# A change to a kernel

A Trainium2 kernel in Tile. Each change is traced through the code before it is run; then its result is given, and at the end why.

## The reference

~~~python
import numpy as np
import jax
import jax.numpy as jnp
def _softmax(x, axis=-1):
    return jax.nn.softmax(x, axis=axis)
def _gelu(x):
    return jax.nn.gelu(x, approximate=True)
def _silu(x):
    return jax.nn.silu(x)
def _sigmoid(x):
    return jax.nn.sigmoid(x)
def _layernorm(x, axis=-1, eps=1e-05):
    m = jnp.mean(x, axis=axis, keepdims=True)
    v = jnp.var(x, axis=axis, keepdims=True)
    return (x - m) / jnp.sqrt(v + eps)
def _scatter_add(tgt, idx, src, axis=0):
    return tgt.at[idx].add(src)
def _segment_sum(src, seg, n):
    return jax.ops.segment_sum(src, seg, n)
kernel_name = 'mk_adaln_d1_jaxref_r4_bd6188'
def setup_inputs(seed: int=0):
    np.random.seed(seed)
    _w = jnp.asarray
    def _L0_attn_setup():
        import jax, jax.numpy as jnp
        import numpy as np
        D_MODEL = 256
        N_HEADS = 16
        SEQ_LEN = 512
        BATCH = 4
        D_HEAD = D_MODEL // N_HEADS
        key = jax.random.key(seed)
        ks = jax.random.split(key, 5)
        s = 1.0 / np.sqrt(D_MODEL)
        x = jax.random.normal(ks[0], (BATCH, SEQ_LEN, D_MODEL), dtype=jnp.float32)
        W_qkv = jax.random.uniform(ks[1], (3 * D_MODEL, D_MODEL), jnp.float32, -s, s)
        b_qkv = jax.random.uniform(ks[2], (3 * D_MODEL,), jnp.float32, -s, s)
        W_o = jax.random.uniform(ks[3], (D_MODEL, D_MODEL), jnp.float32, -s, s)
        b_o = jax.random.uniform(ks[4], (D_MODEL,), jnp.float32, -s, s)
        return {'x': x, 'W_qkv': W_qkv, 'b_qkv': b_qkv, 'W_o': W_o, 'b_o': b_o}
    _L0_attn_in = _L0_attn_setup()
    def _L0_ffn_setup():
        import jax, jax.numpy as jnp
        import numpy as np
        D_MODEL, D_FF, N_EXPERTS, TOP_K = (256, 512, 8, 2)
        B, S = (2, 512)
        key = jax.random.key(seed)
        k1, k2, k3, k4 = jax.random.split(key, 4)
        scale = 0.02
        return {'x': jax.random.normal(k1, (B, S, D_MODEL), dtype=jnp.float32), 'gate_w': jax.random.normal(k2, (D_MODEL, N_EXPERTS), dtype=jnp.float32) * scale, 'w1': jax.random.normal(k3, (N_EXPERTS, D_MODEL, D_FF), dtype=jnp.float32) * scale, 'w2': jax.random.normal(k4, (N_EXPERTS, D_FF, D_MODEL), dtype=jnp.float32) * scale}
    _L0_ffn_in = _L0_ffn_setup()
    _L0_c = _w((lambda *s: np.random.randn(*s).astype(np.float32) * 0.05)(4, 256))
    _L0_wmod = _w((lambda *s: np.random.randn(*s).astype(np.float32) * 0.05)(256, 6 * 256) * 256 ** (-0.5))
    _d = {'L0_attn_x': _L0_attn_in['x'], 'L0_attn_W_qkv': _L0_attn_in['W_qkv'], 'L0_attn_b_qkv': _L0_attn_in['b_qkv'], 'L0_attn_W_o': _L0_attn_in['W_o'], 'L0_attn_b_o': _L0_attn_in['b_o'], 'L0_ffn_gate_w': _L0_ffn_in['gate_w'], 'L0_ffn_w1': _L0_ffn_in['w1'], 'L0_ffn_w2': _L0_ffn_in['w2'], 'L0_c': _L0_c, 'L0_wmod': _L0_wmod}
    _x0 = _d['L0_attn_x']
    _d['L0_attn_x'] = jax.random.normal(jax.random.fold_in(jax.random.key(seed), 1), (4, 1024, 256), dtype=_x0.dtype)
    del _x0
    return _d
def reference(L0_attn_x, L0_attn_W_qkv, L0_attn_b_qkv, L0_attn_W_o, L0_attn_b_o, L0_ffn_gate_w, L0_ffn_w1, L0_ffn_w2, L0_c, L0_wmod):
    def _L0_attn_ref(x, W_qkv, b_qkv, W_o, b_o):
        import jax, jax.numpy as jnp
        import numpy as np
        D_MODEL = 256
        N_HEADS = 16
        SEQ_LEN = 512
        BATCH = 4
        D_HEAD = D_MODEL // N_HEADS
        b, t, d = x.shape
        qkv = x @ W_qkv.T + b_qkv
        qkv = qkv.reshape(b, t, 3, N_HEADS, D_HEAD)
        Q, K, V = jnp.moveaxis(qkv, 2, 0)
        Q = Q.transpose(0, 2, 1, 3)
        K = K.transpose(0, 2, 1, 3)
        V = V.transpose(0, 2, 1, 3)
        scores = jnp.einsum('bhqd,bhkd->bhqk', Q, K) / np.sqrt(D_HEAD)
        causal = jnp.triu(jnp.full((t, t), -jnp.inf, dtype=scores.dtype), k=1)
        attn = jax.nn.softmax(scores + causal, axis=-1)
        O = jnp.einsum('bhqk,bhkd->bhqd', attn, V)
        O = O.transpose(0, 2, 1, 3).reshape(b, t, d)
        return O @ W_o.T + b_o
    def _L0_ffn_ref(x, gate_w, w1, w2):
        import jax, jax.numpy as jnp
        import numpy as np
        D_MODEL, D_FF, N_EXPERTS, TOP_K = (256, 512, 8, 2)
        B, S = (2, 512)
        router_logits = jnp.einsum('bsd,de->bse', x, gate_w)
        top_logits, top_idx = jax.lax.top_k(router_logits, TOP_K)
        top_w = jax.nn.softmax(top_logits, axis=-1)
        combine = jnp.sum(jax.nn.one_hot(top_idx, N_EXPERTS, dtype=x.dtype) * top_w[..., None], axis=-2)
        h = jax.nn.silu(jnp.einsum('bsd,edf->ebsf', x, w1))
        y = jnp.einsum('ebsf,efd->ebsd', h, w2)
        out = jnp.einsum('ebsd,bse->bsd', y, combine)
        return out
    x = L0_attn_x
    mod = (_silu(L0_c) @ L0_wmod).reshape(L0_c.shape[0], 6, 1, -1)
    sa, ca, ga, sb, cb, gb = (mod[:, 0], mod[:, 1], mod[:, 2], mod[:, 3], mod[:, 4], mod[:, 5])
    ga = (2 * (ga >= 0) - 1) * jnp.maximum(jnp.abs(ga), 0.25)
    gb = (2 * (gb >= 0) - 1) * jnp.maximum(jnp.abs(gb), 0.25)
    h = _layernorm(x, axis=-1) * (1 + ca) + sa
    x = x + ga * _L0_attn_ref(h, L0_attn_W_qkv, L0_attn_b_qkv, L0_attn_W_o, L0_attn_b_o)
    h = _layernorm(x, axis=-1) * (1 + cb) + sb
    x = x + gb * _L0_ffn_ref(h, L0_ffn_gate_w, L0_ffn_w1, L0_ffn_w2)
    return x
_drawn_inputs = setup_inputs
def setup_inputs(seed=0):
    import zlib
    import numpy as np
    out = dict(_drawn_inputs(seed))
    spreads = {}
    factors = {'L0_attn_W_qkv': 7.467,
     'L0_attn_b_qkv': 8.0,
     'L0_attn_W_o': 5.903,
     'L0_attn_b_o': 21.513,
     'L0_ffn_gate_w': 4.912,
     'L0_ffn_w1': 4.274,
     'L0_ffn_w2': 4.233,
     'L0_c': 3.062,
     'L0_wmod': 3.011}
    for name, (base, spread) in spreads.items():
        noise = np.random.default_rng([zlib.crc32(name.encode()), seed]).standard_normal(out[name].shape)
        drawn = base * np.exp(spread * noise) if base else spread * noise
        out[name] = jnp.asarray(drawn.astype(out[name].dtype))
    for name, factor in factors.items():
        out[name] = (out[name] * factor).astype(out[name].dtype)
    return out
~~~

## The kernel

This version passes the check below. Parts that the changes do not touch are left out, as marked.

~~~python
from collections import deque
from contextlib import ExitStack
import concourse.bass as bass
import concourse.tile as tile
from concourse import mybir
from concourse.masks import make_identity
from concourse._compat import with_exitstack
F32 = mybir.dt.float32
I32 = mybir.dt.int32
BF16 = mybir.dt.bfloat16
AF = mybir.ActivationFunctionType
ALU = mybir.AluOpType
AX = mybir.AxisListType
PSUM = bass.MemoryType.PSUM
DRAM = bass.MemoryType.DRAM
P = 128
D = 256
NDC = D // P
H = 16
DH = D // H
HW = 32
NQD = H * HW // P
E = 8
FF = 512
NFC = FF // P
BLK = 256
RW = D + 3
EPS = 1e-5
MASKED = -(2.0**127)
SCALE = 1.0 / DH**0.5
def layer_norm_pieces(nc, pool, x_b, eps, tag):
# ... lines 32 to 34 left out
    def stats(t):
        st = pool.tile([P, 6], F32, tag=f"st{tag}", name=f"st{tag}")
# ... lines 37 to 60 left out
    nc.scalar.activation(out, ps, AF.Identity, bias=bias, scale=scale)
# ... lines 62 to 79 left out
):
    nc = tc.nc
    B, T, _ = x.shape
    NT = T // P
    NH = T // 512
    NTOK = B * T
# ... lines 86 to 88 left out
    NB = NFULL + NHALF
    EARLY = -(-(2 * (NTOK - T) - E * (BLK - 1)) // BLK)
    ROWS = NTOK + BLK
    JUNK = E * ROWS
    const = ctx.enter_context(tc.tile_pool(name="const", bufs=1))
    xpool = ctx.enter_context(tc.tile_pool(name="xpool", bufs=1))
    dram = ctx.enter_context(tc.tile_pool(name="dram", bufs=1, space=DRAM))
    slots = dram.tile([JUNK + BLK, RW], F32, name="slots")
    blank = dram.tile([BLK, RW], F32, name="blank")
    mods = dram.tile([B, 4, D], F32, name="mods")
    def ctile(shape, name, dtype=F32):
        return const.tile(shape, dtype, tag=name, name=name)
# ... lines 101 to 110 left out
    for j in range(4):
        nc.gpsimd.affine_select(
            out=extra, in_=extra, compare_op=ALU.not_equal, fill=-1.0, base=-HW * j - DH,
            pattern=[[0, 1]], channel_multiplier=1,
# ... lines 115 to 117 left out
    nc.gpsimd.affine_select(
        out=cmask[:, 512 - P : 512], in_=cmask[:, 512 - P : 512], compare_op=ALU.is_ge, fill=MASKED,
        base=0, pattern=[[-1, P]], channel_multiplier=1,
    )
    qmask, unit = ctile([P, P], "qmask", BF16), ctile([P, P], "unit", BF16)
    nc.gpsimd.tensor_copy(qmask, cmask[:, 512 - P : 512])
    nc.gpsimd.tensor_copy(unit, ident)
    lower, upto = ctile([P, E, E], "lower"), ctile([P, E, E], "upto")
    for mask, op in ((lower, ALU.is_gt), (upto, ALU.is_ge)):
        nc.gpsimd.memset(mask, 1.0)
        nc.gpsimd.affine_select(
            out=mask, in_=mask, compare_op=op, fill=0.0, base=0,
            pattern=[[1, E], [-1, E]], channel_multiplier=0,
        )
    before, ones = ctile([P, P], "before"), ctile([P, P], "ones")
    nc.gpsimd.memset(ones, 1.0)
    nc.gpsimd.memset(before, 1.0)
    nc.gpsimd.affine_select(
        out=before, in_=before, compare_op=ALU.is_gt, fill=0.0, base=0,
        pattern=[[1, P]], channel_multiplier=-1,
    )
    def counted(pattern, name, base=0, channel=0):
        shape = [P, *(n for _, n in pattern)]
        i = ctile(shape, name + "_i", I32)
        nc.gpsimd.iota(i, pattern=pattern, base=base, channel_multiplier=channel)
        f = ctile(shape, name)
        nc.gpsimd.tensor_copy(f, i)
        return i, f
    token = counted([[T, B], [P, NT]], "token", 0, 1)[0]
    batch = counted([[1, B], [0, NT]], "batch")[1]
    batches = counted([[0, BLK // P], [1, B]], "batches")[1]
    ebase = counted([[ROWS, E]], "ebase")[1]
    steps = counted([[BLK, NTOK // BLK]], "steps")[1]
    sizes = EARLY, NFULL - EARLY, NHALF
    blocks = counted([[1, max(sizes)]], "blocks")[1]
    tables = [ctile([P, 2, n], f"table{i}", I32) for i, n in enumerate(sizes)]
    blank_at = ctile([P, E], "blank_at", I32)
    taken, taken2 = ctile([P, E + 1], "taken"), ctile([P, E + 1], "taken2")
    cumt = ctile([P, NT + 1, E], "cumt")
    nc.gpsimd.memset(cumt, 0.0)
    eps = ctile([P, 1], "eps")
    nc.gpsimd.memset(eps, EPS)
    top_w = ctile([P, B, 2, NT], "top_w")
    modT = ctile([P, 4, B], "modT")
# ... lines 162 to 215 stand in the diff
    def apart(inst, group, others, reason):
        for o in others:
            tc.declare_no_dep(inst, group=o, reason=reason)
        tc.add_to_no_dep_group(group, inst)
    def in_order(inst):
        tc.keep_in_program_order(inst)
    def route_pieces(b, misc):
        route = {}
        def begin():
            route["md"] = tmp("md", [P, 2, D])
            for k in range(2):
                nc.sync.dma_start(out=route["md"][:, k, :], in_=mods[b, 2 + k, :].partition_broadcast(P))
            route["ln"], route["ln_pieces"] = layer_norm_pieces(nc, rp, xs[b], eps, "b")
        def ln(*ks):
            for k in ks:
                route["ln_pieces"][k]()
        def row(t):
            if t == 0:
                route["hr"], route["lg"] = tmp("hr", [P, NT, RW]), tmp("lg", [P, NT, E])
            mv, rs = route["ln"]
            r = route["hr"][:, t, 0:D]
            in_order(nc.vector.scalar_tensor_tensor(
                r, xs[b][:, t, :], mv[:, t, 0:1], route["md"][:, 0, :], ALU.subtract, ALU.mult
            ))
            nc.vector.scalar_tensor_tensor(r, r, rs[:, t : t + 1], route["md"][:, 1, :], ALU.mult, ALU.add)
        def turned(half, dc):
            if dc == 0:
                route["h2T"] = tmp("h2T", [P, NDC, 512])
            ps = misc()
            for i in range(4):
                nc.tensor.transpose(
                    ps[:, i * P : (i + 1) * P], route["hr"][:, 4 * half + i, dc * P : (dc + 1) * P], ident
                )
            nc.scalar.copy(route["h2T"][:, dc, :], ps)
        def logits(half):
            ps = misc()
            for i in range(4):
                for dc in range(NDC):
                    nc.tensor.matmul(
                        ps[:, i * E : (i + 1) * E], route["h2T"][:, dc, i * P : (i + 1) * P], gw[:, dc, :],
# ... lines 256 to 348 left out
        ps = misc()[:, 0:E]
# ... lines 350 to 398 left out
    def early_pieces(misc):
# ... lines 400 to 406 left out
        def rest():
# ... lines 408 to 440 left out
    NJ = BLK // P
# ... lines 442 to 447 left out
        table, at = tables[grid[i][0]], grid[i][1]
# ... lines 449 to 478 left out
        for dc in range(NDC):
# ... lines 480 to 483 left out
    def hidden(xt, w, bank, hs):
        n = xt.shape[2]
        nf = 512 // n
        for fc0 in range(0, NFC, nf):
            ps = bank().rearrange("p (c n) -> p c n", n=n)
            for k in range(nf):
                fc = fc0 + k
                for dc in range(NDC):
                    nc.tensor.matmul(
                        ps[:, k, :], w[:, dc, fc * P : (fc + 1) * P], xt[:, dc, :],
                        start=(dc == 0), stop=(dc == NDC - 1),
                    )
            nc.scalar.activation(hs[:, fc0 : fc0 + nf, :], ps, AF.Silu)
        return hs
    def answered(i, xb, hs, w, gs, ps, y):
# ... lines 499 to 505 left out
        for j in range(nj):
            nc.vector.tensor_tensor(y[:, j, :], ps[:, j, :], gs[:, j, :], ALU.mult)
            added = nc.gpsimd.indirect_dma_start(
                out=out_rows, out_offset=bass.IndirectOffsetOnAxis(ap=xb[:, j, D : D + 1].bitcast(I32), axis=0),
                in_=y[:, j, :], in_offset=None, bounds_check=NTOK - 1, oob_is_err=False, compute_op=ALU.add,
            ).ins
            others = (f"block{i}", "begun last") if i < FIRST else (f"block{i}",)
            apart(added, f"block{i}", others, "a token is once at most in a block, and early ones have none of the last batch")
    FIRST = 2
    with ExitStack() as actx:
        def pool(name, bufs, **kw):
            return actx.enter_context(tc.tile_pool(name=name, bufs=bufs, **kw))
        xnp = pool("xnp", 1)
        apool = pool("apool", 1)
        ocp = pool("ocp", 3)
        nrm = pool("nrm", 2)
        wgp = pool("wgp", 1)
        small = pool("small", 3)
        htp = pool("htp", 1)
        qkc = pool("qkc", 2)
        pp = pool("pp", 10)
        mxp = pool("mxp", 3)
        dnp = actx.enter_context(tc.tile_pool(name="dnp", bufs=3, space=DRAM))
        ps_sc = pool("ps_sc", 7, space=PSUM)
        ps_av = pool("ps_av", 1, space=PSUM)
        def atile(shape, name):
            return apool.tile(shape, F32, tag=name, name=name)
        def load(ap_in, shape, name, eng=nc.sync):
# ... lines 534 to 557 stand in the diff
        qTs, kTs = [None] * 3, [None] * 3
        for i in ((NU - 3) % 3, (NU - 2) % 3):
            qTs[i], kTs[i] = atile([P, T], f"qT{i}"), atile([P, T], f"kT{i}")
# ... lines 561 to 579 stand in the diff
                for f in pieces:
                    f()
                st["hT", b] = htp.tile([P, NDC, T], F32, tag="hT", name="hT")
            def piece(half, dc):
                def run():
                    if dc == 0:
                        st["xn", b] = normalized(nc, xnp, xs[b], *st["ln", b], half, "a")
                    transposed(
                        nc, misc(), st["xn", b], dc, ident,
                        st["hT", b][:, dc, half * 512 : (half + 1) * 512],
                        scale1[:, dc, b : b + 1], modT[:, dc, b : b + 1],
                    )
                return run
            out = [piece(h, dc) for h in range(NH) for dc in range(NDC)]
            return [lambda f=out[0]: (begin(), f())] + out[1:]
        def v_pieces(b):
            def piece(t):
                def run():
                    ps = misc()
                    for dc in range(NDC):
                        nc.tensor.matmul(
                            ps[:, 0:D], st["hT", b][:, dc, t * P : (t + 1) * P], wv_s[:, dc, :],
                            start=(dc == 0), stop=(dc == NDC - 1),
                        )
                    nc.vector.tensor_tensor(
                        vaug[b % 2][:, t, :, 0:DH],
                        ps[:, 0:D].rearrange("p (h d) -> p h d", d=DH),
                        bv_s.rearrange("p (h d) -> p h d", d=DH),
                        ALU.add,
                    )
                return run
            return [piece(t) for t in range(NT)]
        def qk_pieces(b, c):
            def piece(which, part):
                def run():
                    if part == 0:
                        st[which, b, c] = qkc.tile([P, T], F32, tag=which, name=which)
                    w = wq_s if which == "qc" else wk_s
                    cols = slice(part * 256, (part + 1) * 256)
                    ps = misc()[:, 0:256]
                    for dc in range(NDC):
                        nc.tensor.matmul(
                            ps, w[:, dc, c * P : (c + 1) * P], st["hT", b][:, dc, cols],
                            start=(dc == 0), stop=(dc == NDC - 1),
                        )
                    bias, scale = (bq_s, SCALE) if which == "qc" else (bk_s, 1.0)
                    nc.scalar.activation(
                        st[which, b, c][:, cols], ps, AF.Identity, bias=bias[:, c : c + 1], scale=scale
                    )
                return run
            return [piece(w, part) for part in range(T // 256) for w in ("qc", "kc")]
        def spread(u):
            def run():
                b, qd = divmod(u, NQD)
                nc.sync.dma_start(out=qTs[u % 3][DH : P : HW, :], in_=zrows)
                for src, dst in ((st["qc", b, qd // 2], qTs[u % 3]), (st["kc", b, qd // 2], kTs[u % 3])):
                    for j in range(4):
                        r = 64 * (qd % 2) + DH * j
                        nc.sync.dma_start(out=dst[HW * j : HW * j + DH, :], in_=src[r : r + DH, :])
            return run
        m_steps = (
            [(3 - i, 0) for i in range(4)] + [(4 + i, 0) for i in range(4)] + [(7 - i, 1) for i in range(4)]
        )
        def m_step(u, i, j):
            qt, kb = m_steps[i]
            half = qt // 4
            last = kb == half
            n = (qt % 4 + 1) * P if last else 512
            ps = bank("ps_max")
            r = HW * j
            nc.tensor.matmul(
                ps[:, 0:n], qTs[u % 3][r : r + HW, qt * P : (qt + 1) * P],
                kTs[u % 3][r : r + HW, kb * 512 : kb * 512 + n], start=True, stop=True,
            )
            if not last:
                if ("mf", u) not in st:
                    st["mf", u] = mxp.tile([P, 4, 4], F32, tag="mf", name="mf")
                nc.vector.tensor_reduce(st["mf", u][:, j, qt - 4 : qt - 3], ps, AX.X, ALU.max)
                return
            if ("mx", u, half) not in st:
                st["mx", u, half] = mxp.tile([P, 4, 4], F32, tag="mx", name="mx")
            nc.vector.tensor_tensor_reduce(
                out=unused[:, 0:n], in0=ps[:, 0:n], in1=cmask[:, 512 - n : 512], scale=1.0,
                scalar=st["mf", u][:, j, qt - 4 : qt - 3] if kb else MASKED, op0=ALU.add, op1=ALU.max,
                accum_out=st["mx", u, half][:, j, qt % 4 : qt % 4 + 1],
            )
        def max_rows(u, half):
            def run():
                ps = misc()[0:16, 0:P]
                nc.tensor.transpose(ps, st["mx", u, half].rearrange("p j i -> p (j i)"), ident)
                rows = mxp.tile([16, P], F32, tag="rows", name="rows")
                nc.scalar.copy(rows, ps)
                nc.sync.dma_start(
# ... lines 673 to 678 stand in the diff
            r0 = max(0, kt - 4 * qb) * P
            n = 512 - r0
            ps = bank("ps_s")
            r = HW * j
            nc.tensor.matmul(
                ps[:, 0:n], kTs[u % 3][r : r + HW, kt * P : (kt + 1) * P],
                qTs[u % 3][r : r + HW, qb * 512 + r0 : (qb + 1) * 512], start=True, stop=kt < 4 * qb,
            )
            return ps
        def weigh(i, scores, tiled):
            qb, kt = s_steps[i]
            n = 512 - max(0, kt - 4 * qb) * P
            if kt >= 4 * qb:
                w = HW if tiled else P
                for ps in scores:
                    for k in range(0, P, w):
                        nc.tensor.matmul(ps[k : k + w, 0:P], qmask[:, k : k + w], unit, start=False, stop=True)
            return [exponential(ps, n) for ps in scores]
        def exponential(ps, n):
            pt = pp.tile([P, 512], F32, tag="pt", name="pt")
            nc.scalar.activation(pt[:, 0:n], ps[:, 0:n], AF.Exp)
            return pt
        def av_step(u, i, pts):
            b, qd = divmod(u, NQD)
            qb, kt = s_steps[i]
            r0 = max(0, kt - 4 * qb) * P
            if kt == 0:
                st["av"] = ps_av.tile([P, 512], F32, tag="av", name="av")
            av = st["av"]
            for j in range(4):
                nc.tensor.matmul(
                    av[HW * j : HW * (j + 1), r0:512], vaug[b % 2][:, kt, 4 * qd + j, :],
                    pts[j][:, 0 : 512 - r0], start=(kt == 0), stop=(kt == 4 * qb + 3),
# ... lines 712 to 717 left out
            if ("oc", b, qd // 2) not in st:
                st["oc", b, qd // 2] = ocp.tile([P, T], F32, tag="oc", name="oc")
            oc = st["oc", b, qd // 2]
# ... lines 721 to 726 left out
            def invert():
# ... lines 728 to 731 left out
                nc.sync.dma_start(
                    out=rec[at : at + 64, :], in_=inv.unsqueeze(1).to_broadcast([4, DH, 512])
                )
                st["rec", u, qb] = rec
            def divide():
                rec = st.pop(("rec", u, qb))
                nc.gpsimd.tensor_tensor(
                    oc[at : at + 64, cols], oc[at : at + 64, cols], rec[at : at + 64, :], ALU.mult
                )
            return [invert, divide]
        def gate_pieces(b):
            def load():
                st["ga"] = ga = wgp.tile([P, D], F32, tag="ga", name="ga")
                nc.sync.dma_start(out=ga, in_=mods[b, 0, :].partition_broadcast(P))
            def gate_bias():
                in_order(nc.vector.tensor_tensor(st["ga"], bo_s, st["ga"], ALU.mult))
            def add(t):
                in_order(nc.vector.tensor_tensor(xs[b][:, t, :], xs[b][:, t, :], st["ga"], ALU.add))
            def weigh():
                st["wg", b] = wgp.tile([P, 2, D], F32, tag="wg", name="wg")
                nc.gpsimd.tensor_tensor(
                    st["wg", b], wo_s, st["ga"].unsqueeze(1).to_broadcast([P, 2, D]), ALU.mult
                )
            return [load, gate_bias] + [lambda t=t: add(t) for t in range(NT)], [load, weigh]
        def wo_pieces(b):
            def piece(t):
                def run():
                    ps = misc()
                    for c in range(2):
                        nc.tensor.matmul(
                            ps[:, 0:D], st["oc", b, c][:, t * P : (t + 1) * P], st["wg", b][:, c, :],
                            start=(c == 0), stop=(c == 1),
                        )
                    nc.vector.tensor_tensor(xs[b][:, t, :], xs[b][:, t, :], ps[:, 0:D], ALU.add)
                    if t % 4 == 3:
                        at = slice(t - 3, t + 1)
                        begun = nc.sync.dma_start(out=out_view[b, :, at, :], in_=xs[b][:, at, :]).ins
                        if b < B - 1:
                            apart(begun, "begun", ("begun",), "each token is written once")
                        else:
                            others = "begun", "begun last", *(f"block{i}" for i in range(FIRST))
# ... lines 773 to 787 stand in the diff
                w = xs[1 + i].rearrange("p t d -> p (t d)")
                kc = qkc.tile([P, T], F32, tag="kc", name="kc")
                xb = kc[:, 0 : NJ * RW].rearrange("p (j d) -> p j d", d=RW)
                fetch_rows(i, xb)
                half = NDC * FF
                wa, wb = load_weights(
                    i, w[:, 0:half].rearrange("p (c f) -> p c f", f=FF),
                    w[:, half : 2 * half].rearrange("p (c d) -> p c d", d=D),
                )
                first[i].update(xb=xb, wa=wa, wb=wb)
            def prepare(i):
                if i == 0:
                    h = st["first hs"] = htp.tile([P, NDC, T], F32, tag="hT", name="hT")
                    for k in range(FIRST):
                        first[k]["hs"] = h[:, k, :].rearrange("p (c n) -> p c n", n=BLK)
                    for name in ("xt", "y"):
                        qc = qkc.tile([P, T], F32, tag="qc", name="qc")
                        for k in range(FIRST):
                            first[k][name] = qc[:, 512 * k : 512 * (k + 1)].rearrange("p (a n) -> p a n", n=BLK)
                f = first[i]
                share = mxp.tile([P, 4, 4], F32, tag="mf", name="mf")[:, 0:NJ, 0:B]
                gs = xs[0][:, B + NJ * i : B + NJ * (i + 1), :]
                f["xt"] = turned(f["xb"], misc().rearrange("p (c n) -> p c n", n=BLK), f["xt"])
                f["gs"] = gates_of(f["xb"], share, gs)
            def loads():
                for i in range(FIRST):
                    load(i)
            return [*early_pieces(misc), loads, lambda: None] + [lambda i=i: prepare(i) for i in range(FIRST)]
        def first_hidden(i):
            f = first[i]
            hidden(f["xt"], f["wa"], misc, f["hs"])
        def first_answer(i):
# ... lines 820 to 826 stand in the diff
        step = 0
# ... lines 828 to 847 stand in the diff
                for k in range(B):
# ... lines 849 to 855 stand in the diff
                    choices, last = map(deque, route_pieces(b - 1, misc))
                if (b, qd, i) == (B - 1, 1, 2):
                    sends = last
                    ends, table, rest, *loads = first_pieces()
                    for k, f in enumerate((ends, table, rest)):
                        sends[k] = lambda f=f, send=sends[k]: (send(), f())
                    sends.extend(loads)
# ... lines 863 to 882 stand in the diff
                    if todo:
                        todo.popleft()()
                if gates:
                    gates.popleft()()
                early = b == B - 1 and (qd, i) < (1, 2)
                sending = early or not choices
                for _ in range(2 - i % 2 if b == B - 1 and not early else 1):
                    if choices and not (early and len(choices) < 19):
                        choices.popleft()()
                if sends and sending:
                    sends.popleft()()
                step += 1
            while b + 1 < B and len(todo) > 1:
                todo.popleft()()
            if u + 1 < NU:
                todo.appendleft(max_rows(u + 1, 1))
        finish(pending)
# ... lines 900 to 903 left out
        invert, divide = (f for _, f in soon)
# ... lines 905 to 911 left out
    with ExitStack() as ectx:
        def pool(name, bufs, **kw):
            return ectx.enter_context(tc.tile_pool(name=name, bufs=bufs, **kw))
# ... lines 915 to 950 left out
        sends.extend(lambda e=e: blanks(e) for e in range(0, E, 2))
# ... lines 952 to 955 left out
        ready, last = None, None
        for i in range(FIRST, NB + 2):
# ... lines 958 to 988 left out
            if last is not None:
                answered(
                    *last, ps_y.tile([P, NJ, D], F32, tag="y", name="ps_y"),
# ... lines 992 to 995 left out
            last = (i, xb1, hs, wb1, gs1) if ready is not None and i <= NB else None
            ready = new
def kernel(**inputs):
# ... lines 999 to 1002 left out
    def by_head(m):
        padded = np.zeros((H, HW, m.shape[1]), m.dtype)
# ... lines 1005 to 1009 left out
    wo = by_head(np.ascontiguousarray(a["attn_W_o"].T))
    wo[0, DH] = a["attn_b_o"]
# ... lines 1012 to 1028 left out
    for name, v in laid.items():
        v = np.ascontiguousarray(v)
        arrays[f"in_{name}_dram"] = v
        args.append(
            nc.dram_tensor(f"in_{name}_dram", v.shape, mybir.dt.from_np(v.dtype), kind="ExternalInput").ap()
        )
    args.append(nc.dram_tensor("out_0_dram", laid["x"].shape, F32, kind="ExternalOutput").ap())
# ... lines 1036 to 1039 left out
~~~

## The check

Each version is built for the chip and then run in the instruction-level simulator with its race detector on. The run must end, and the outputs must be finite and agree with the reference within bounds. A version can fail by a data race, a semaphore race, a deadlock, NaN or inf, wrong values, a read of memory that it has not written, or a refusal by the build. The simulator fills memory that was never written with NaN and refuses most reads of bytes that still belong to an earlier tile. Tile gives a tile its slot at its first write; tiles of one tag take their slots in the order in which the code first writes them, while other ready work may be reordered; a deadlock over slots is found when the kernel is built.

## Change 1, to the kernel above

~~~diff
--- before.py
+++ after.py
@@ -162,54 +162,7 @@
     scale1 = ctile([P, 2, B], "scale1")
     gw = ctile([P, NDC, E], "gw")
     wq_s, wk_s = ctile([P, NDC, D], "wq_s"), ctile([P, NDC, D], "wk_s")
-    with tc.tile_pool(name="setup", bufs=1) as sp, tc.tile_pool(name="setup2", bufs=2) as sp2, tc.tile_pool(
-        name="setup_ps", bufs=2, space=PSUM
-    ) as sps:
-        sc = sp.tile([P, NDC, B], F32, name="sc")
-        nc.scalar.dma_start(out=sc, in_=cT.rearrange("(c p) b -> p c b", p=P))
-        wm = sp.tile([P, NDC, 6 * D], F32, name="wm")
-        nc.scalar.dma_start(out=wm, in_=wmod.rearrange("(c p) n -> p c n", p=P))
-        for w, w_s in ((wq, wq_s), (wk, wk_s)):
-            padded = sp2.tile([P, NDC, H, HW], F32, name="padded")
-            nc.sync.dma_start(out=padded, in_=w.rearrange("(c p) (h w) -> p c h w", p=P, w=HW))
-            nc.gpsimd.tensor_copy(w_s.rearrange("p c (h d) -> p c h d", d=DH), padded[:, :, :, 0:DH])
-        nc.scalar.activation(sc, sc, AF.Silu)
-        ps_m = sps.tile([P, 4, B], F32, name="ps_m")
-        for n in range(4):
-            for dc in range(NDC):
-                nc.tensor.matmul(
-                    ps_m[:, n, :], wm[:, dc, n * P : (n + 1) * P], sc[:, dc, :],
-                    start=(dc == 0), stop=(dc == NDC - 1),
-                )
-        nc.vector.tensor_copy(modT, ps_m)
-        nc.vector.tensor_scalar(scale1[:, 0:2, :], modT[:, 2:4, :], 1.0, None, ALU.add)
-        rest = sp.tile([B, 4, D], F32, name="rest")
-        for n in range(2):
-            ps_g = sps.tile([B, 512], F32, name="ps_g")
-            for dc in range(NDC):
-                nc.tensor.matmul(
-                    ps_g, sc[:, dc, :], wm[:, dc, 512 * (n + 1) : 512 * (n + 2)],
-                    start=(dc == 0), stop=(dc == NDC - 1),
-                )
-            nc.vector.tensor_copy(rest[:, 2 * n : 2 * n + 2, :], ps_g.rearrange("b (i d) -> b i d", d=D))
-        rows = sp.tile([B, 4, D], F32, name="rows")
-        g = rest[:, 0:4:3, :]
-        sg = sp.tile([B, 2, D], F32, name="sg")
-        nc.gpsimd.tensor_scalar(sg, g, 0.0, 2.0, ALU.is_ge, ALU.mult)
-        nc.vector.scalar_tensor_tensor(g, g, -1.0, g, ALU.mult, ALU.max)
-        nc.vector.tensor_scalar(g, g, 0.25, None, ALU.max)
-        nc.vector.scalar_tensor_tensor(rows[:, 0:2, :], sg, -1.0, g, ALU.add, ALU.mult)
-        nc.gpsimd.tensor_scalar(rows[:, 2, :], rest[:, 2, :], 1.0, None, ALU.add)
-        nc.gpsimd.tensor_copy(rows[:, 3, :], rest[:, 1, :])
-        nc.scalar.dma_start(out=mods, in_=rows)
-    with tc.tile_pool(name="fill", bufs=1) as fp:
-        fill = fp.tile([P, BLK // P, RW], F32, name="fill")
-        nc.gpsimd.memset(fill, 0.0)
-        nc.gpsimd.iota(
-            fill[:, :, D].bitcast(I32), pattern=[[0, BLK // P]], base=NTOK, channel_multiplier=0
-        )
-        for rows in (blank, slots[JUNK : JUNK + BLK, :]):
-            nc.scalar.dma_start(out=rows.rearrange("(p j) d -> p j d", p=P), in_=fill)
+    sc = ctile([P, NDC, B], "sc")
     rp = ctx.enter_context(tc.tile_pool(name="rp", bufs=1))
     def tmp(name, shape, dtype=F32):
         return rp.tile(shape, dtype, tag=name, name=name)
@@ -534,24 +487,36 @@
             t = atile(shape, name)
             eng.dma_start(out=t, in_=ap_in)
             return t
+        nc.scalar.dma_start(out=sc, in_=cT.rearrange("(c p) b -> p c b", p=P))
+        wm = [[pp.tile([P, 512], F32, tag="pt", name="wm") for _ in range(NDC)] for _ in range(3)]
+        def load_modulation(n, eng):
+            for dc in range(NDC):
+                eng.dma_start(out=wm[n][dc], in_=wmod[dc * P : (dc + 1) * P, 512 * n : 512 * (n + 1)])
+        load_modulation(0, nc.scalar)
+        padded = []
+        for name, w in (("qc", wq), ("kc", wk)):
+            padded.append(qkc.tile([P, T], F32, tag=name, name="padded").rearrange("p (c h w) -> p c h w", c=NDC, w=HW))
+            nc.sync.dma_start(out=padded[-1], in_=w.rearrange("(c p) (h w) -> p c h w", p=P, w=HW))
         bq_s, bk_s = atile([P, 2], "bq_s"), atile([P, 2], "bk_s")
         for src, dst in ((bq, bq_s), (bk, bk_s)):
             for a in range(2):
-                nc.scalar.dma_start(
-                    out=dst[64 * a : 64 * a + 64, :],
-                    in_=src.rearrange("(j w) n -> j w n", w=HW)[:, 0:DH, a : NQD : 2],
-                )
-        nc.vector.tensor_scalar(bq_s, bq_s, SCALE, None, ALU.mult)
+                nc.sync.dma_start(
+                    out=dst[64 * a : 64 * (a + 1), :],
+                    in_=src.rearrange("(j w) n -> j w n", w=HW)[:, 0:DH, a:NQD:2],
+                )
         wv_s = load(wv.rearrange("(c p) n -> p c n", p=P), [P, NDC, D], "wv_s")
-        bv_s = load(bv.partition_broadcast(P), [P, D], "bv_s", nc.scalar)
+        bv_s = load(bv.partition_broadcast(P), [P, D], "bv_s")
+        for n in (1, 2):
+            load_modulation(n, nc.sync)
+        wo_s = atile([P, 2, D], "wo_s")
+        for c in range(2):
+            nc.sync.dma_start(
+                out=wo_s[:, c, :], in_=wo.rearrange("(h w) d -> h w d", w=HW)[8 * c : 8 * (c + 1), 0:DH, :]
+            )
+        bo_s = load(wo[DH : DH + 1, :].to_broadcast([P, D]), [P, D], "bo_s")
+        nc.sync.dma_start(out=gw, in_=gate_w.rearrange("(c p) e -> p c e", p=P))
         for b in range(1, B):
             nc.sync.dma_start(out=xs[b], in_=x_view[b])
-        wo_s = atile([P, 2, D], "wo_s")
-        for h in range(H):
-            r = DH * (h % 8)
-            nc.sync.dma_start(out=wo_s[r : r + DH, h // 8, :], in_=wo[HW * h : HW * h + DH, :])
-        bo_s = load(wo[DH : DH + 1, :].to_broadcast([P, D]), [P, D], "bo_s")
-        nc.sync.dma_start(out=gw, in_=gate_w.rearrange("(c p) e -> p c e", p=P))
         NU = B * NQD
         vaug = [None] * 2
         vaug[B % 2] = atile([P, NT, H, HW], f"vaug{B % 2}")
@@ -561,19 +526,60 @@
         vaug[(B - 1) % 2] = atile([P, NT, H, HW], f"vaug{(B - 1) % 2}")
         i = (NU - 1) % 3
         qTs[i], kTs[i] = atile([P, T], f"qT{i}"), atile([P, T], f"kT{i}")
-        for v in vaug:
-            nc.gpsimd.memset(v[:, :, :, DH:HW], 1.0)
         for i in range(3):
             nc.gpsimd.memset(qTs[i], 0.0)
             nc.scalar.copy(kTs[i], extra.to_broadcast([P, T]))
-        unused = atile([P, 512], "unused")
+            if i < 2:
+                nc.gpsimd.tensor_copy(
+                    (wq_s, wk_s)[i].rearrange("p c (h d) -> p c h d", d=DH), padded[i][:, :, :, 0:DH]
+                )
+        for v in vaug:
+            nc.gpsimd.memset(v[:, :, :, DH:HW], 1.0)
         zrows = dnp.tile([4, T], F32, tag="zrows", name="zrows")
         nc.sync.dma_start(out=zrows, in_=qTs[0][0:4, :])
+        unused = atile([P, 512], "unused")
         st = {}
         def bank(name):
             return ps_sc.tile([P, 512], F32, tag="sc", name=name)
         def misc():
             return bank("ps_mi")
+        def modulate():
+            nc.scalar.activation(sc, sc, AF.Silu)
+            ps = bank("ps_m")[:, 0 : 4 * B].rearrange("p (n b) -> p n b", b=B)
+            for n in range(4):
+                for dc in range(NDC):
+                    nc.tensor.matmul(
+                        ps[:, n, :], wm[0][dc][:, n * P : (n + 1) * P], sc[:, dc, :],
+                        start=(dc == 0), stop=(dc == NDC - 1),
+                    )
+            nc.vector.tensor_copy(modT, ps)
+            nc.vector.tensor_scalar(scale1[:, 0:2, :], modT[:, 2:4, :], 1.0, None, ALU.add)
+        def modulate_rest():
+            def tile():
+                return ocp.tile([P, T], F32, tag="oc", name="mod")[0:B].rearrange("b (i d) -> b i d", d=D)
+            rest, rows, sg = tile(), tile(), tile()[:, 0:2]
+            for n in range(2):
+                ps = bank("ps_g")[0:B]
+                for dc in range(NDC):
+                    nc.tensor.matmul(ps, sc[:, dc, :], wm[n + 1][dc], start=(dc == 0), stop=(dc == NDC - 1))
+                in_order(nc.vector.tensor_copy(rest[:, 2 * n : 2 * n + 2, :], ps.rearrange("b (i d) -> b i d", d=D)))
+            g = rest[:, 0:4:3, :]
+            nc.vector.tensor_scalar(sg, g, 0.0, 2.0, ALU.is_ge, ALU.mult)
+            nc.vector.scalar_tensor_tensor(g, g, -1.0, g, ALU.mult, ALU.max)
+            nc.vector.tensor_scalar(g, g, 0.25, None, ALU.max)
+            nc.vector.scalar_tensor_tensor(rows[:, 0:2, :], sg, -1.0, g, ALU.add, ALU.mult)
+            nc.vector.tensor_scalar(rows[:, 2, :], rest[:, 2, :], 1.0, None, ALU.add)
+            nc.vector.tensor_copy(rows[:, 3, :], rest[:, 1, :])
+            nc.sync.dma_start(out=mods, in_=rows)
+        def blank_rows():
+            fill = ocp.tile([P, T], F32, tag="oc", name="fill")[:, 0 : BLK // P * RW]
+            fill = fill.rearrange("p (j d) -> p j d", d=RW)
+            nc.gpsimd.memset(fill, 0.0)
+            nc.gpsimd.iota(
+                fill[:, :, D].bitcast(I32), pattern=[[0, BLK // P]], base=NTOK, channel_multiplier=0
+            )
+            for rows in (blank, slots[JUNK : JUNK + BLK, :]):
+                nc.sync.dma_start(out=rows.rearrange("(p j) d -> p j d", p=P), in_=fill)
         def ln_pieces(b):
             def begin():
                 st["ln", b], pieces = layer_norm_pieces(nc, small, xs[b], eps, "a")
@@ -673,6 +679,27 @@
                     out=qTs[u % 3][DH : P : HW, half * 512 : (half + 1) * 512], in_=rows
                 )
             return run
+        def m_alone(u, i):
+            qt, kb = m_steps[i]
+            half = qt // 4
+            last = kb == half
+            n = (qt % 4 + 1) * P if last else 512
+            kind = ("mx", u, half) if last else ("mf", u)
+            if kind not in st:
+                st[kind] = mxp.tile([P, 4, 4], F32, tag=kind[0], name=kind[0])
+            pss = []
+            for j in range(4):
+                pss.append(bank("ps_max"))
+                r = HW * j
+                nc.tensor.matmul(
+                    pss[j][:, 0:n], qTs[u % 3][r : r + HW, qt * P : (qt + 1) * P],
+                    kTs[u % 3][r : r + HW, kb * 512 : kb * 512 + n], start=True, stop=not last,
+                )
+            if last:
+                for ps in pss:
+                    nc.tensor.matmul(ps[:, n - P : n], unit, qmask, start=False, stop=True)
+            for j, ps in enumerate(pss):
+                nc.vector.tensor_reduce(st[kind][:, j, qt % 4 : qt % 4 + 1], ps[:, 0:n], AX.X, ALU.max)
         s_steps = [(qb, kt) for qb in range(NH) for kt in range(4 * qb + 4)]
         def s_step(u, i, j):
             qb, kt = s_steps[i]
@@ -773,15 +800,6 @@
                             apart(begun, "begun last", others, "the first blocks have no tokens of the last batch")
                 return run
             return [piece(t) for t in range(NT)]
-        for f in (
-            ln_pieces(0) + qk_pieces(0, 0) + [spread(0)] + qk_pieces(0, 1)
-            + [spread(1)] + v_pieces(0)
-        ):
-            f()
-        for i in range(len(m_steps)):
-            for j in range(4):
-                m_step(0, i, j)
-        max_rows(0, 0)()
         first = [{} for _ in range(FIRST)]
         def first_pieces():
             def load(i):
@@ -820,7 +838,7 @@
             f = first[i]
             ps = misc().rearrange("p (j d) -> p j d", d=D)
             answered(i, f["xb"], f["hs"], f["wb"], f["gs"], ps, f["y"])
-        todo = deque([max_rows(0, 1)])
+        todo = deque()
         soon = deque()
         gates, choices, sends = deque(), deque(), deque()
         pending = None
@@ -828,20 +846,53 @@
         def finish(av):
             for k, f in enumerate(av_step(*av)):
                 soon.append((step + 3 + 2 * k, f))
+        modulate()
+        for f in ln_pieces(0) + qk_pieces(0, 0) + [spread(0), modulate_rest] + qk_pieces(0, 1) + [spread(1)]:
+            f()
+        values = deque(v_pieces(0))
+        for i in range(4):
+            m_alone(0, i)
+        values.popleft()()
+        max_rows(0, 0)()
+        for i in range(4, 8):
+            m_alone(0, i)
+            while len(values) > 7 - i:
+                values.popleft()()
+        blank_rows()
+        st["rest"] = ln_pieces(1) + qk_pieces(1, 0), v_pieces(1) + qk_pieces(1, 1)
+        todo.extend(st["rest"][0][:10])
+        gates.extend(gate_pieces(0)[0])
+        def four_heads(u, i):
+            pts = weigh(i, [s_step(u, i, j) for j in range(4)], True)
+            if pending is not None:
+                finish(pending)
+            return u, i, pts
+        for i in range(8, 12):
+            m_alone(0, i)
+            pending = four_heads(0, i - 8)
+        nc.vector.tensor_tensor(st["mx", 0, 1], st["mx", 0, 1], st["mf", 0], ALU.max)
+        max_rows(0, 1)()
+        for i in range(4):
+            m_alone(1, i)
+            todo.popleft()()
+        todo.appendleft(max_rows(1, 0))
+        step = 4
         for u in range(NU):
             b, qd = divmod(u, NQD)
             if u + 2 < NU:
                 spread(u + 2)()
-            if qd == 0 and b + 1 < B:
+            if u > 0 and qd == 0 and b + 1 < B:
                 st["rest"] = ln_pieces(b + 1) + qk_pieces(b + 1, 0), v_pieces(b + 1) + qk_pieces(b + 1, 1)
             if b + 1 < B:
                 one, two = st["rest"]
-                todo.extend((one[:10], one[10:], two[:10], two[10:])[qd])
+                if u > 0:
+                    todo.extend((one[:10], one[10:], two[:10], two[10:])[qd])
             if qd == 1 and 0 < b < B - 1:
                 todo.extend(wo_pieces(b - 1))
             if qd == 0:
                 biases, weights = gate_pieces(b)
-                gates.extend(biases)
+                if u > 0:
+                    gates.extend(biases)
             if qd == 2 and b < B - 1:
                 gates.extend(weights)
             if u == NU - 2:
@@ -849,7 +900,7 @@
                     nc.sync.dma_start(out=gb[:, k, :], in_=mods[k, 1, :].partition_broadcast(P))
             if qd == 2 and 0 < b < B - 1:
                 choices, sends = map(deque, route_pieces(b - 1, misc))
-            for i in range(len(s_steps)):
+            for i in range(4 if u == 0 else 0, len(s_steps)):
                 if (b, qd, i) == (B - 1, 0, 7):
                     todo.extend(wo_pieces(b - 1))
                 if (b, qd, i) == (B - 1, 0, 8):
@@ -863,20 +914,19 @@
                 if (b, qd, i) == (B - 1, 1, 4):
                     gates.extend(weights)
                 pts, scores = [], []
-                together = u + 1 == NU
-                for j in range(4):
+                if u + 1 == NU:
+                    pending = four_heads(u, i)
+                for j in range(4 if u + 1 < NU else 0):
                     scores.append(s_step(u, i, j))
-                    if u + 1 < NU:
-                        m_step(u + 1, i, (j + 2) % 4)
-                    if together and j == 3:
-                        pts.extend(weigh(i, scores, True))
-                    elif j % 2 and not together:
+                    m_step(u + 1, i, (j + 2) % 4)
+                    if j % 2:
                         pts.extend(weigh(i, scores[j - 1 :], j == 1))
-                    if j == (3 if together else 1) and pending is not None:
+                    if j == 1 and pending is not None:
                         finish(pending)
-                if u + 1 < NU and m_steps[i] == (4, 0):
-                    todo.appendleft(max_rows(u + 1, 0))
-                pending = u, i, pts
+                if u + 1 < NU:
+                    pending = u, i, pts
+                    if m_steps[i] == (4, 0) and u > 0:
+                        todo.appendleft(max_rows(u + 1, 0))
                 while soon and soon[0][0] <= step:
                     soon.popleft()[1]()
                 for _ in range(2 if (b, qd) == (B - 1, 0) else 1):
~~~

### Trace

1. The hunks, in diff order.
 - a: the `setup`, `setup2`, `setup_ps` and `fill` pools go; `sc` becomes a `const` tile `[128, 2, 4]`.
 - b: `wm` becomes six `pp` tiles of tag "pt"; `padded` takes one `qkc` slot of "qc" and one of "kc"; the `bq_s`/`bk_s` loads move to sync; the `tensor_scalar` on `bq_s` is deleted; `wo_s` loads in two DMAs.
 - c: the memset order changes; `wq_s`/`wk_s` copies move to gpsimd beside the memsets; `modulate`, `modulate_rest` and `blank_rows` are added (`sc` banks, "oc" tiles).
 - d: `m_alone` is added (four "sc" banks, "mx"/"mf" tiles).
 - e: the old prologue goes; a new prologue interleaves maxima, values and unit 0's first four score steps.
 - f: the loop starts at i = 4 for u = 0; `four_heads` also serves the last unit.

2. Hunk a/b, "pt" slots. Six `wm` tiles take six of ten slots, all written by DMA before any `exponential`. Their readers are `modulate` (`wm[0]`) and `modulate_rest` (`wm[1]`, `wm[2]`), both emitted before `four_heads(0, 0)`. Later, step i holds 4 tiles while `pending` holds 4, so 8 of 10. No slot cycle forms.

3. Hunk b, `padded`. 2·16·32 = 1024 = T columns, so the view is exact. Writer: the sync DMA; reader: the gpsimd copy for i = 0 (`wq_s`) and i = 1 (`wk_s`), before `qk_pieces(0, 0)` reads the weights. The order "qc" then "kc" matches `(wq_s, wk_s)[i]`. The third "qc" tile, (0, 1), reuses the padded slot after that copy. It closes.

4. Hunk b, `wo_s`. For c = 0, heads 0 to 7, rows 0 to 15 of each 32 give 8·16 = 128 rows of 256, in the order r = 16·(h % 8) + w, as the removed loop placed them. The `bq` load already uses a three-dim source against a two-dim destination of equal element count. Row `wo[DH]` still feeds `bo_s`.

5. Hunk b, the removed line `nc.vector.tensor_scalar(bq_s, bq_s, SCALE, None, ALU.mult)`. Does another line now scale the query bias? The reader in `qk_pieces` is unchanged: `bias, scale = (bq_s, SCALE)`, then `nc.scalar.activation(..., AF.Identity, bias=bias[:, c : c + 1], scale=scale)`. The Trainium skill's ScalarE page gives `func(scale * in + bias)`: the scale multiplies the input only. The new code loads `bq_s` from `bq` by DMA and nothing else writes it. The host function is not in the diff and fed the passing version, which multiplied on the device. So queries become 0.25·(h Wq) + bq in place of 0.25·(h Wq + bq): the bias is four times too large. No added line mentions `SCALE`.

6. Size of that error. `b_qkv` is uniform within 1/16, times 8, so within 0.5, standard deviation near 0.29. The query error is 0.75·bq, near 0.22 per dimension. Keys have weights within 0.467 (deviation 0.27) over 256 inputs of size about one, hence deviation near 4.3. Over 16 dimensions the score error is about 0.22·4.3·4 = 3.7. It varies with the key, so softmax does not cancel it. Attention weights change by factors of e to the several, against score deviations near 18. The mixture of values changes for many rows, then `W_o` and the top-2 router see it. The values stay finite, since the maxima are taken over the same altered scores.

7. Hunk c, `modulate_rest`. "oc" has three slots for rest, sg and rows; each is [4, 1024] used on four partitions. `rows[:, 0:2]` comes from sg and g, `rows[:, 2]` from rest 2, `rows[:, 3]` from rest 1, so all 1024 columns are written before the DMA to `mods`. `blank_rows` takes a fourth "oc" tile once one is released; 2·259 = 518 columns are memset, then column D gets the iota. `mods` is first read by `gate_pieces(0)`, emitted later.

8. Hunk d, `m_alone`. For i = 0: qt = 3, kb = 0, n = 512; four K = 32 matmuls go to four separate banks, then `matmul(ps[:, n - P : n], unit, qmask, start=False)`. unit.T @ qmask = qmask[query, key], and `cmask` keeps query ≥ key, so the orientation is right. The accumulation adds where the first matmul set bits. It is a full-row matmul after a K = 32 one in one bank, the form `weigh` uses with w = P. i = 4: qt = 4, not last, fills "mf" column 0. i = 11: qt = 4, kb = 1, n = 128, fills "mx" column 0. The later `tensor_tensor` max joins matching columns, all 16 written. Do four banks plus four score banks exceed seven? The eighth waits for a reduce that needs only its own bank, so it proceeds.

9. Hunk e, row DH. `max_rows(0, 0)` writes query columns 0 to 511 only; `m_alone(0, 4..11)` reads columns 512 up, still zero in that row. `four_heads(0, 0..3)` covers s_steps (0, 0) to (0, 3), half 0 only. `max_rows(0, 1)` precedes step 4.

10. Hunk e, `hT` with one slot. values: one popped, then lengths 3, 2, 1, 0 after i = 4..7, so all eight v pieces are emitted before `ln_pieces(1)` runs from `todo`. Four pops run exactly its four pieces.

11. Hunk f. u = 0 runs i = 4..11, with `m_step(1, 4..11)` completing unit 1 after `m_alone(1, 0..3)`. `max_rows(1, 0)` is at the front of `todo` and runs in that loop's first trip; the `u > 0` guard prevents a second one. `finish` for (0, 3) falls in trip i = 4 with step 4.

12. Forecast: the reshuffled slots, banks and masks all close on the printed lines. The lost scaling of `bq_s` is certain on every schedule and shifts scores by several units, so the build and run should complete with finite outputs that miss the reference.

Verdict before the run: it gives wrong values (chance of passing: 4 in 100).

### Result

The version gave wrong values.

~~~text
output 0 (4, 1024, 256): relative error 5.950e-01 (under 2e-2 is asked for); farthest at (0, 446, 48): -7.200772285461426 for 7.033106327056885
~~~

## Trying a fix

Step 5 found this fault: with the `tensor_scalar` by `SCALE` gone, `bq_s` reaches the query activation four times too large. The relative error 5.950e-01 and the finite pair -7.200772285461426 for 7.033106327056885 at (0, 446, 48) fit the shifted scores of step 6.

~~~diff
--- before.py
+++ after.py
@@ -505,4 +505,5 @@
                     in_=src.rearrange("(j w) n -> j w n", w=HW)[:, 0:DH, a:NQD:2],
                 )
+        nc.vector.tensor_scalar(bq_s, bq_s, SCALE, None, ALU.mult)
         wv_s = load(wv.rearrange("(c p) n -> p c n", p=P), [P, NDC, D], "wv_s")
         bv_s = load(bv.partition_broadcast(P), [P, D], "bv_s")
~~~

The product after both `bq_s` loads makes the activation give 0.25·(h Wq) + 0.25·bq again, while `bk_s` keeps its scale of 1. The two DMAs write all 128 partitions and both columns first, and no tile, slot or bank is added. The main risk is a second numerical fault in the new prologue, hidden under the large error; the masks, maxima and modulation columns recount correctly, so a pass is likely. Chance of passing: 93 in 100.

The patched version passed the check.

The pass confirms that the missing multiply was the whole of the failure, and bears out the inference that the left-out host code does not scale `bq`. The patch cures the fault with one VectorE instruction on a [128, 2] tile and gives up only the deletion of that line. `bk_s` needs no such line. The change's other hunks passed together, and none was tested alone.

## Why change 1 failed

The rule that decides the case is on the Trainium skill's ScalarE page: an ACTIVATE computes `func(scale * in + bias)`, so the scale does not reach the bias. Before the change, the VectorE multiply of `bq_s` by SCALE = 1/16**0.5 = 0.25 protected the unchanged reader in `qk_pieces`. A chip would be harmed too: the arithmetic is the engine's own, though no chip run is shown.

The trace in hindsight. The trace's forecast was right. Step 5 decided it, and step 6 rightly expected a large finite error. Step 11 holds too: no line puts an entry ahead of `max_rows(1, 0)` in `todo` before the first trip pops it. Step 1 is loose in item c: the copies into `wq_s` and `wk_s` were issued on gpsimd before the change as well, so only their place moves. Step 5 leans on the left-out host function, inferred from the passing version's device multiply; the pass of the patched version supports that inference. That pass, in the simulator, also settles for the check the doubts over slots, banks and row order in steps 2 to 4 and 7 to 11.

To carry over. When a change drops a multiply on an activation's bias, check that the bias still reaches the instruction at the scale that the formula needs, since ScalarE applies `scale` to the input alone.
